# A change to a kernel

A Trainium2 kernel in raw Bass. Each change is traced through the code before it is run; then its result is given, and at the end why.

## The inputs

From the reference program:

~~~python
kernel_name = 'mk_recurrent_d1_jaxref_r4_81d2bf'
_drawn_inputs = setup_inputs
def setup_inputs(seed: int=0):
    np.random.seed(seed)
    _w = jnp.asarray
    def _L0_attn_setup():
        import jax, jax.numpy as jnp
        import numpy as np
        D_MODEL = 256
        NUM_HEADS = 16
        HEAD_DIM = D_MODEL // NUM_HEADS
        MAX_SEQ_LEN = 512
        def _rope_tables(seq_len, head_dim):
            inv_freq = 1.0 / 10000.0 ** (jnp.arange(0, head_dim, 2, dtype=jnp.float32) / head_dim)
            pos = jnp.arange(seq_len, dtype=jnp.float32)
            freqs = jnp.einsum('i,j->ij', pos, inv_freq)
            return (jnp.cos(freqs), jnp.sin(freqs))
        def _apply_rope(x, cos_half, sin_half):
            x_even = x[..., ::2]
            x_odd = x[..., 1::2]
            rot_even = x_even * cos_half - x_odd * sin_half
            rot_odd = x_even * sin_half + x_odd * cos_half
            return jnp.stack([rot_even, rot_odd], axis=-1).reshape(x.shape)
        key = jax.random.key(seed)
        ks = jax.random.split(key, 9)
        B, S = (2, 512)
        glorot = lambda k: jax.random.normal(k, (D_MODEL, D_MODEL), dtype=jnp.float32) * (1.0 / np.sqrt(D_MODEL))
        return {'x': jax.random.normal(ks[0], (B, S, D_MODEL), dtype=jnp.float32), 'wq': glorot(ks[1]), 'bq': jnp.zeros((D_MODEL,), jnp.float32), 'wk': glorot(ks[2]), 'bk': jnp.zeros((D_MODEL,), jnp.float32), 'wv': glorot(ks[3]), 'bv': jnp.zeros((D_MODEL,), jnp.float32), 'wo': glorot(ks[4]), 'bo': jnp.zeros((D_MODEL,), jnp.float32)}
    _L0_attn_in = _L0_attn_setup()
    def _L0_ffn_setup():
        import jax, jax.numpy as jnp
        import numpy as np
        DIM = 256
        HIDDEN = 768
        SCALE = 1.0 / 127.0
        def _dequant(w_int, dtype):
            return w_int.astype(dtype) * jnp.asarray(SCALE, dtype)
        key = jax.random.key(seed)
        k_x, k_g, k_u, k_d = jax.random.split(key, 4)
        x = jax.random.normal(k_x, (4, 512, DIM), dtype=jnp.float32)
        w_gate = jax.random.randint(k_g, (HIDDEN, DIM), -127, 128, dtype=jnp.int32)
        w_up = jax.random.randint(k_u, (HIDDEN, DIM), -127, 128, dtype=jnp.int32)
        w_down = jax.random.randint(k_d, (DIM, HIDDEN), -127, 128, dtype=jnp.int32)
        return {'x': x, 'w_gate': w_gate, 'w_up': w_up, 'w_down': w_down}
    _L0_ffn_in = _L0_ffn_setup()
    _d = {'L0_attn_x': _L0_attn_in['x'], 'L0_attn_wq': _L0_attn_in['wq'], 'L0_attn_bq': _L0_attn_in['bq'], 'L0_attn_wk': _L0_attn_in['wk'], 'L0_attn_bk': _L0_attn_in['bk'], 'L0_attn_wv': _L0_attn_in['wv'], 'L0_attn_bv': _L0_attn_in['bv'], 'L0_attn_wo': _L0_attn_in['wo'], 'L0_attn_bo': _L0_attn_in['bo'], 'L0_ffn_w_gate': _L0_ffn_in['w_gate'], 'L0_ffn_w_up': _L0_ffn_in['w_up'], 'L0_ffn_w_down': _L0_ffn_in['w_down']}
    _x0 = _d['L0_attn_x']
    _d['L0_attn_x'] = jax.random.normal(jax.random.fold_in(jax.random.key(seed), 1), (8, 512, 256), dtype=_x0.dtype)
    del _x0
    return _d
def setup_inputs(seed=0):
    import zlib
    import numpy as np
    out = dict(_drawn_inputs(seed))
    spreads = {'L0_attn_bq': (0.0, 0.1),
     'L0_attn_bk': (0.0, 0.1),
     'L0_attn_bv': (0.0, 0.1),
     'L0_attn_bo': (0.0, 0.1)}
    factors = {}
    for name, (base, spread) in spreads.items():
        noise = np.random.default_rng([zlib.crc32(name.encode()), seed]).standard_normal(out[name].shape)
        drawn = base * np.exp(spread * noise) if base else spread * noise
        out[name] = jnp.asarray(drawn.astype(out[name].dtype))
    for name, factor in factors.items():
        out[name] = (out[name] * factor).astype(out[name].dtype)
    return out
~~~

## The kernel

This version passes the check below. Parts that the changes do not touch are left out, as marked.

~~~python
from contextlib import ExitStack
import numpy as np
import concourse.bass as bass
from concourse import mybir
ALU = mybir.AluOpType
ACT = mybir.ActivationFunctionType
AX = mybir.AxisListType
F32 = mybir.dt.float32
F32R = mybir.dt.float32r
I32 = mybir.dt.int32
BF16 = mybir.dt.bfloat16
P = 128
BATCH, SEQ, DM = 8, 512, 256
HEADS, HD = 16, 16
HID = 768
TT = SEQ // P
KT = DM // P
HT = HID // P
PAIRS = HEADS // 2
GROUPS = HEADS // 4
ST = 4 * HD
VW = HD + 1
CHUNKS = 6
SLOTS = 5
WORK_BANKS, B_BANKS = 2, 3
QSCALE = float(HD) ** -0.5
WSCALE = 1.0 / 127.0
EPS = 1e-5
NEG = -1e9 / QSCALE
C_ID, C_MASK, C_COS, C_SIN = 0, P, P + SEQ, P + SEQ + TT * HD
C_ALL = C_SIN + TT * HD
def shape_constants():
    inv_freq = (np.float32(1.0) / np.float32(10000.0) ** (np.arange(0, HD, 2, dtype=np.float32) / np.float32(HD)))
    freqs = np.arange(SEQ, dtype=np.float32)[:, None] * inv_freq.astype(np.float32)[None, :]
    cos, sin = np.cos(freqs), np.sin(freqs)
    cos2 = np.repeat(cos, 2, axis=1)
    sin2 = np.stack([-sin, sin], axis=-1).reshape(SEQ, HD)
    by_tile = lambda t: t.reshape(TT, P, HD).transpose(1, 0, 2).reshape(P, TT * HD)
    mask = np.zeros((P, SEQ), np.float32)
    mask[:, SEQ - P:] = np.where(np.arange(P)[None, :] > np.arange(P)[:, None], NEG, 0.0)
    return np.concatenate([np.eye(P, dtype=np.float32), mask, by_tile(cos2), by_tile(sin2)], axis=1).astype(np.float32)
B_PARTS = [[(h, kt, col) for kt, col in part] for part in ([(0, 0)], [(1, 0), (3, 384)], [(2, 0)]) for h in range(2)]
A_PARTS = [[(h, TT - 1 - kt, col) for h, kt, col in part] for part in B_PARTS]
WIDTH = [SEQ, SEQ, SEQ, SEQ, SEQ // 2, SEQ // 2]
def slot_of(c):
    return (c, 0) if c < 4 else (4, (c - 4) * (SEQ // 2))
P_AT = [[next((slot_of(c)[0], slot_of(c)[1] + col) for c, parts in enumerate(B_PARTS) for hh, k, col in parts
              if (hh, k) == (h, kt)) for h in range(2)] for kt in range(TT)]
PV_ORDER = [0, 1, 3, 2]
WORK = {"T2": ("act", "q_st2_ready"), "T1q": ("act", "q_st_ready"), "T1k": ("act", "k_st_ready"),
        "XT": ("act", "xt_ready"), "QK": ("dve", "qk_ready"), "V": ("dve", "v_ready"), "ON": ("dve", "attn_ready"),
        "AT": ("act", "at_ready"), "OP": ("dve", "prod_ready"), "FT": ("dve", "res_ready"), "G": ("act", "gated"),
        "U": ("dve", "hid_ready"), "DN": ("act", "silu_ready"), "WT": ("act", "wt_ready")}
WT_USES = 11
AHEAD = {"B": 0, "T2": 1, "A": 2, "MX": 2, "T1q": 3, "T1k": 3, "HI": 4, "LO": 4}
STEP = ("PV2 B0 A0 + B1 T1q A1 + PV3 B2 A2 + HI B3 A3 + T1k PV0 B4 + A4 B5 T2 + LO A5 PV1 + MX").split()
STEP_PARTS = STEP.count("+")
def fillers(b, s):
    nb, pb = b + 1, b - 1
    ffn = lambda j: [("G", nb, j), ("U", nb, j)] + ([("HL", nb, j - 1)] if j else [])
    token_tile = lambda t: [("QK", nb, t), ("V", nb, t)] + [("ROPE", nb, 4 * t + k) for k in range(4)]
    return {
        0: [("LN", nb, 0), ("DN", b, 1), ("XT", nb, 0), ("XT", nb, 1)],
        1: token_tile(0) + [("ON", pb, 3)] + token_tile(1),
        2: [("AT", pb, 0), ("AT", pb, 1)] + token_tile(2),
        3: token_tile(3) + [("OP", pb, 0), ("OP", pb, 1), ("ON", b, 0)],
        4: [("FT", pb, 0), ("FT", pb, 1)] + ffn(0),
        5: [("ON", b, 1)] + ffn(1) + ffn(2),
        6: ffn(3) + ffn(4),
        7: [("ON", b, 2)] + ffn(5) + [("HL", nb, 5), ("DN", nb, 0)],
    }[s]
def steps(b):
    items = []
    for s in range(PAIRS):
        fill, at, plus = fillers(b, s), 0, 0
        for token in STEP:
            kind, c = (token[:-1], int(token[-1])) if token[0] in "ABP" else (token, None)
            if kind == "+":
                plus += 1
                upto = len(fill) * plus // STEP_PARTS
                items += fill[at:upto]
                at = upto
            elif kind == "PV":
                if (c < 2) == (s % 2 == 1):
                    g = (b * PAIRS + s - 1) // 2
                    items.append((kind, g // GROUPS, g % GROUPS * TT + c))
            else:
                n = b * PAIRS + s + AHEAD[kind]
                items.append((kind, n // PAIRS, n % PAIRS * (1 if c is None else CHUNKS) + (c or 0)))
    return items
def plan(b):
    items = [item for item in steps(b) if 0 <= item[1] < BATCH]
    if b < 0:
        at = items.index(("G", 0, 0))
        items = [("WQ", 0, 0)] + items[:at] + [("WT", 0, i) for i in range(WT_USES)] + [("FLAG", 0, 0)] + items[at:]
    return items
def epilogue_plan():
    b = BATCH - 1
    return [("PV", b, 14), ("PV", b, 15), ("ON", b, 3), ("AT", b, 0), ("AT", b, 1), ("OP", b, 0), ("OP", b, 1),
            ("FT", b, 0), ("FT", b, 1)]
class Bank:
    def __init__(self):
        self.of, full, kinds, seen = {}, {"act": 0, "dve": 0}, {}, {}
        for b in range(-1, BATCH + 1):
            segment = plan(b) if b < BATCH else epilogue_plan()
            places = [i for i in (steps(b) if 0 <= b < BATCH else segment) if i[0] in WORK]
            for item in segment:
                if item[0] in WORK:
                    kind, first = item[0], WORK[item[0]][0]
                    at = places.index(item) % WORK_BANKS
                    full[first] += 1
                    kinds[kind] = kinds.get(kind, 0) + 1
                    self.of[item] = (at, full[first], seen.get(at))
                    seen[at] = (kind, kinds[kind])
        middle = [i[0] for i in plan(2) if i[0] in WORK]
        self.full_per = {e: sum(WORK[k][0] == e for k in middle) for e in full}
        self.kind_per = {k: middle.count(k) for k in WORK}
        for one, two in zip(plan(1) + plan(2), plan(3) + plan(4)):
            if one[0] in WORK:
                a, b = self.of[one], self.of[two]
                assert a[0] == b[0] and b[1] - a[1] == 2 * self.full_per[WORK[one[0]][0]]
                assert a[2][0] == b[2][0] and b[2][1] - a[2][1] == 2 * self.kind_per[a[2][0]]
def build(nc, x, wq, bq, wk, bk, wv, bv, wo, bo, w_gate, w_up, w_down, consts, out):
    with ExitStack() as ctx:
        def sb(name, shape, dt):
            return ctx.enter_context(nc.sbuf_tensor(name, shape, dt))
        def sem(name):
            return ctx.enter_context(nc.semaphore(name))
        cst = sb("cst", [P, C_ALL], F32)
# ... lines 130 to 137 left out
        wgu_lo = sb("wgu_lo", [P, 2, KT, HID], F32R)
        wd_hi = sb("wd_hi", [P, HT, DM], F32R)
        wd_lo = sb("wd_lo", [P, HT, DM], F32R)
        xn = sb("xn", [P, TT, DM], F32)
        stats = sb("stats", [P, TT, 6], F32)
        mean_var = sb("mean_var", [P, TT, 2], F32)
        rstd = sb("rstd", [P, TT], F32)
# ... lines 145 to 147 left out
        qk_raw = sb("qk_raw", [P, 2, 2 * DM], F32)
        rope_b = sb("rope_b", [P, 2 * DM], F32)
        rot = sb("rot", [P, 2, TT, 2 * DM], F32)
        vals = sb("vals", [P, 2, TT, 288], F32)
        q_nat = sb("q_nat", [P, 4, TT, 2, ST], F32)
        k_nat = sb("k_nat", [P, 2, TT, 2, ST], F32)
# ... lines 154 to 157 left out
        masked = sb("masked", [P, 2, SEQ], BF16)
        probs = sb("probs", [P, 2 * SLOTS, SEQ], F32)
        o_t = sb("o_t", [P, SEQ], F32)
# ... lines 161 to 166 left out
        h_lo = sb("h_lo", [P, HT, SEQ], F32R)
        gate = sb("gate", [P, 2, KT, SEQ], F32)
        res = sb("res", [P, TT, DM], F32)
        lo_sq = sb("lo_sq", [P, 12], F32)
        flag_i = sb("flag_i", [P, 1], I32)
        w3_raw = rot[:, 0, :, :].rearrange("p t c -> p (t c)")[:, 0:KT * 3 * DM].rearrange("p (k c) -> p k c", k=KT)
        wo_raw = rot[:, 1, :, :].rearrange("p t c -> p (t c)")[:, 0:KT * DM].rearrange("p (k c) -> p k c", k=KT)
        w_nat = probs[:, 0:9, :].rearrange("p (w a) c -> p w (a c)", w=3)
        ps_a = [ctx.enter_context(nc.psum_tensor(f"ps_a{i}", [P, SEQ], F32)) for i in range(2)]
        ps_b = [ctx.enter_context(nc.psum_tensor(f"ps_b{i}", [P, SEQ], F32)) for i in range(B_BANKS)]
        ps_o = ctx.enter_context(nc.psum_tensor("ps_o", [P, SEQ], F32))
        ps_w = [ctx.enter_context(nc.psum_tensor(f"ps_w{i}", [P, SEQ], F32)) for i in range(WORK_BANKS)]
        const_in = sem("const_in"); w3_in = sem("w3_in"); ffn_w_in = sem("ffn_w_in"); x_in = sem("x_in")
        res_in = sem("res_in"); out_stored = sem("out_stored")
        full = {"act": sem("work_full_for_act"), "dve": sem("work_full_for_dve")}
        w3_hi_ready = sem("w3_hi_ready"); w3_ready = sem("w3_ready"); ffn_w_float = sem("ffn_w_float")
        wt_hi = sem("wt_hi"); wt_ready = sem("wt_ready"); lo_squares = sem("lo_squares"); lo_max = sem("lo_max"); flag_set = sem("flag_set")
        dve_passed = sem("dve_passed"); pool_passed = sem("pool_passed")
        zeroed = sem("zeroed"); half_set = sem("half_set")
        stats_ready = sem("stats_ready"); aggr_ready = sem("aggr_ready"); rstd_ready = sem("rstd_ready")
        xn_ready = sem("xn_ready")
        xt_hi_ready = sem("xt_hi_ready"); xt_ready = sem("xt_ready")
        qk_ready = sem("qk_ready"); v_ready = sem("v_ready"); rope_parts = sem("rope_parts"); rot_ready = sem("rot_ready")
        hi_ready = sem("hi_ready"); lo_ready = sem("lo_ready")
        q_st_ready = sem("q_st_ready"); k_st_ready = sem("k_st_ready"); q_st2_ready = sem("q_st2_ready")
        a_full = sem("a_full"); a_taken = sem("a_taken"); max_hi = sem("max_hi"); max_ready = sem("max_ready")
        b_full = sem("b_full"); exp_done = sem("exp_done"); masked_done = sem("masked_done")
        pv_done = sem("pv_done"); o_t_ready = sem("o_t_ready"); inv_ready = sem("inv_ready"); attn_ready = sem("attn_ready")
# ... lines 195 to 201 left out
        MIDDLE = (BATCH - 2) // 2
        def need(eng, s, value, per_batch, it, apart=None):
            if it is not None:
                assert value > 0
                wait = eng.wait_ge(s, it * (2 * per_batch) + value)
                if apart:
                    wait.then_inc(apart, 1)
            elif value > 0:
                eng.wait_ge(s, value)
        def run(eng, do):
            for item in plan(-1) + plan(0):
                do(item, None)
            with eng.Fori(0, MIDDLE) as it:
                for item in plan(1) + plan(2):
                    do(item, it)
            for item in plan(BATCH - 1) + epilogue_plan():
                do(item, None)
        def wait_full(eng, name, item, it):
            need(eng, full[name], bank.of[item][1], bank.full_per[name], it)
        def w_of(item):
            return ps_w[bank.of[item][0]]
        def wt_cols(i):
            return P * (2 if i < 8 and i % 2 else 4)
        def wt_view(gate_up, down, i):
            if i < 8:
                w, k, half = i // 4, i // 2 % 2, i % 2
                return gate_up[:, w, k, half * 512:half * 512 + wt_cols(i)]
            return down[:, 2 * (i - 8):2 * (i - 8) + 2, :].rearrange("p j d -> p (j d)")
        def tanh_at(b, j):
            return b * (HT + KT) + j + 1
        def rot_of(b, pair, which):
            c = which * DM + pair * 2 * HD
            return rot[:, b % 2, :, c:c + 2 * HD].rearrange("p t (h c) -> p t h c", h=2)
        CONST_LOADS = 1 + 3 + KT
        block = ctx.enter_context(nc.Block())
        @block.sync
        def _(sp):
            by_tile = lambda ap: ap.rearrange("(t p) d -> p t d", p=P)
            sp.dma_start(xn[:], by_tile(x[0])).then_inc(x_in, 16)
            for j, w in enumerate((wq, wk, wv)):
                sp.dma_start(w3_raw[:, :, j * DM:(j + 1) * DM], by_tile(w)).then_inc(w3_in, 16)
            sp.dma_start(wo_raw, by_tile(wo)).then_inc(w3_in, 16)
            sp.dma_start(cst[:], consts).then_inc(const_in, 16)
            for j, v in enumerate((bq, bk, bv)):
                sp.dma_start(bias3[:, j * DM:(j + 1) * DM],
                             v.rearrange("(a d) -> a d", a=1).broadcast_to([P, DM])).then_inc(const_in, 16)
            for k in range(KT):
                sp.dma_start(bo_col[:, k:k + 1], bo[k * P:(k + 1) * P].rearrange("(p a) -> p a", a=1)).then_inc(const_in, 16)
            for j, w in enumerate((w_gate, w_up)):
                sp.dma_start(w_nat[:, j, :].bitcast(I32).rearrange("p (t d) -> p t d", d=DM), by_tile(w)).then_inc(ffn_w_in, 16)
            sp.dma_start(w_nat[:, 2, :].bitcast(I32).rearrange("p (t d) -> p t d", d=HID), by_tile(w_down)).then_inc(ffn_w_in, 16)
            sp.dma_start(res[:], by_tile(x[0])).then_inc(res_in, 16)
            sp.wait_ge(xt_ready, KT)
            sp.dma_start(xn[:], by_tile(x[1])).then_inc(x_in, 16)
            with sp.Fori(1, BATCH - 1) as b:
                sp.wait_ge(xt_ready, b * KT + KT)
                sp.dma_start(xn[:], x[bass.ds(b + 1, 1), :, :].rearrange("a (t p) d -> p (a t) d", p=P)).then_inc(x_in, 16)
                sp.wait_ge(res_ready, b * 2)
                sp.dma_start(out[bass.ds(b - 1, 1), :, :].rearrange("a (t p) d -> p (a t) d", p=P), res[:]).then_inc(out_stored, 16)
                sp.wait_ge(out_stored, b * 16)
                sp.dma_start(res[:], x[bass.ds(b, 1), :, :].rearrange("a (t p) d -> p (a t) d", p=P)).then_inc(res_in, 16)
            for b in (BATCH - 2, BATCH - 1):
                sp.wait_ge(res_ready, (b + 1) * 2)
                sp.dma_start(by_tile(out[b]), res[:]).then_inc(out_stored, 16)
                sp.wait_ge(out_stored, (b + 1) * 16)
                if b + 1 < BATCH:
                    sp.dma_start(res[:], by_tile(x[b + 1])).then_inc(res_in, 16)
# ... lines 269 to 271 left out
            def take_bank(item, it):
                before = bank.of[item][2]
                if before:
                    need(pe, released[before[0]], before[1], bank.kind_per[before[0]], it)
                return w_of(item)
            def done(ins, item):
                ins.then_inc(full[WORK[item[0]][0]], 1)
            def group(dst, terms, middle=()):
                for i, (w, m) in enumerate(terms):
                    if middle and i == 1:
                        with pe.If(flag["has_lo"] > 0):
                            for wl, ml in middle:
                                pe.matmul(dst, wl, ml, start=False, stop=False)
                    last = pe.matmul(dst, w, m, start=(i == 0), stop=(i == len(terms) - 1))
                return last
# ... lines 287 to 424 left out
        def _(act):
            def do(item, it):
                kind, b, i = item
                n = b * PAIRS + i
                if kind == "WQ":
                    act.wait_ge(w3_in, 64)
                    nc.scalar.copy(w3_hi[:], w3_raw).then_inc(w3_hi_ready, 1)
                    nc.scalar.copy(wo_hi[:], wo_raw).then_inc(w3_hi_ready, 1)
                elif kind == "XT":
                    wait_full(act, "act", item, it)
                    nc.scalar.copy(xt_hi[:, i, :], w_of(item)[:, :]).then_inc(xt_hi_ready, 1)
                elif kind == "WT":
                    wait_full(act, "act", item, it)
                    nc.scalar.copy(wt_view(wgu_hi, wd_hi, i), w_of(item)[:, 0:wt_cols(i)]).then_inc(wt_hi, 1)
                elif kind in ("T1q", "T1k", "T2"):
                    wait_full(act, "act", item, it)
                    dst, ready = {"T1q": (q_st[:, i % 2, :], q_st_ready), "T1k": (k_st[:, i % 4, :], k_st_ready),
                                  "T2": (q_st2[:, i % 2, :], q_st2_ready)}[kind]
                    nc.scalar.copy(dst, w_of(item)[:, :]).then_inc(ready, 1)
                elif kind == "B":
                    pair, c = divmod(i, CHUNKS)
                    m = b * PAIRS * CHUNKS + i
                    need(act, b_full, m + 1, PAIRS * CHUNKS, it)
                    if pair % 2 == 0:
                        need(act, pv_done, TT * ((b * PAIRS + pair) // 2 - 1) + (1, 1, 3, 3, 4, 4)[c], TT * GROUPS, it)
                    slot, col = slot_of(c)
                    nc.scalar.activation(probs[:, (pair % 2) * SLOTS + slot, col:col + WIDTH[c]], ps_b[i % B_BANKS][:, 0:WIDTH[c]], ACT.Exp,
                                         scale=QSCALE).then_inc(exp_done, 1)
                elif kind == "PV" and i % TT == TT - 1:
                    need(act, pv_done, b * GROUPS * TT + i + 1, GROUPS * TT, it)
                    nc.scalar.copy(o_t[:, :], ps_o[:, :]).then_inc(o_t_ready, 1)
                elif kind == "AT":
                    wait_full(act, "act", item, it)
                    nc.scalar.copy(at_hi[:, i, :], w_of(item)[:, :]).then_inc(at_hi_ready, 1)
                elif kind == "G":
                    wait_full(act, "act", item, it)
                    if i >= 2:
                        need(act, h_ready, b * HT + i - 1, HT, it)
                    elif b:
                        need(act, silu_ready, b * KT, KT, it)
                    nc.scalar.activation(hid[:, i % 2, :], w_of(item)[:, :], ACT.Tanh,
                                         scale=0.5 * WSCALE).then_inc(tanh_ready, 1)
                elif kind == "HL":
                    need(act, hid_ready, b * HT + i + 1, HT, it)
                    nc.scalar.copy(h_hi[:, i, :], hid[:, i % 2, :]).then_inc(h_hi_ready, 1)
                elif kind == "DN":
                    wait_full(act, "act", item, it)
                    nc.scalar.activation(hid[:, i, :], w_of(item)[:, :], ACT.Tanh,
                                         scale=0.5 * WSCALE).then_inc(tanh_ready, 1)
            run(act, do)
        @block.vector
        def _(dve):
            def do(item, it):
                kind, b, i = item
                n = b * PAIRS + i
                if kind == "WQ":
                    nc.vector.memset(q_nat[:], 0.0).then_inc(zeroed, 1)
                    nc.vector.memset(k_nat[:], 1.0).then_inc(zeroed, 1)
                    nc.vector.memset(vals[:], 1.0).then_inc(zeroed, 1)
                    nc.vector.memset(lo_sq[:], 0.0).then_inc(zeroed, 1)
                    dve.wait_ge(w3_hi_ready, 2)
                    nc.vector.tensor_tensor(w3_lo[:], w3_raw, w3_hi[:].bitcast(F32), ALU.subtract).then_inc(w3_ready, 1)
                    nc.vector.tensor_tensor(wo_lo[:], wo_raw, wo_hi[:].bitcast(F32), ALU.subtract).then_inc(w3_ready, 1)
                    dve.wait_ge(ffn_w_in, 48)
                    for w in range(3):
                        nc.vector.tensor_copy(w_nat[:, w, :], w_nat[:, w, :].bitcast(I32)).then_inc(ffn_w_float, 1)
                    dve.wait_ge(const_in, 16 * CONST_LOADS)
                    dve.wait_ge(zeroed, 4)
                elif kind == "LN":
                    need(dve, x_in, 16 * (b + 1), 16, it)
                    need(dve, aggr_ready, TT * b, TT, it)
                    for tt in range(TT):
                        nc.vector.bn_stats(stats[:, tt, :], xn[:, tt, :]).then_inc(stats_ready, 1)
                    need(dve, stats_ready, TT * (b + 1), TT, it, apart=dve_passed)
                    for tt in range(TT):
                        nc.vector.bn_aggr(mean_var[:, tt, :], stats[:, tt, :]).then_inc(aggr_ready, 1)
                elif kind == "XT":
                    need(dve, xt_hi_ready, b * KT + i + 1, KT, it)
# ... lines 503 to 515 left out
                elif kind == "WT":
                    dve.wait_ge(wt_hi, i + 1)
                    hi, lo = wt_view(wgu_hi, wd_hi, i), wt_view(wgu_lo, wd_lo, i)
                    nc.vector.tensor_tensor(lo, w_of(item)[:, 0:wt_cols(i)], hi.bitcast(F32), ALU.subtract)\
                        .then_inc(wt_ready, 1)
                elif kind == "FLAG":
                    dve.wait_ge(wt_ready, WT_USES)
                    for w in range(WT_USES):
                        lo = wt_view(wgu_lo, wd_lo, w).bitcast(F32)
                        if w:
                            dve.wait_ge(lo_squares, w)
                        nc.vector.tensor_tensor_reduce(out=masked[:, 0, 0:wt_cols(w)], in0=lo, in1=lo, scale=1.0, scalar=0.0,
                                                       op0=ALU.mult, op1=ALU.max, accum_out=lo_sq[:, w:w + 1])\
                            .then_inc(lo_squares, 1)
                    dve.wait_ge(lo_squares, WT_USES)
                    nc.vector.tensor_reduce(lo_sq[:, 11:12], lo_sq[:, 0:WT_USES], AX.X, ALU.max).then_inc(lo_squares, 1)
                    dve.wait_ge(lo_max, 1)
                    nc.vector.tensor_scalar(flag_i[:], lo_sq[:, 0:1], 0.0, None, ALU.is_gt).then_inc(flag_set, 1)
                elif kind == "LO":
                    need(dve, hi_ready, 4 * (n + 1), 4 * PAIRS, it)
                    qn, kn = q_nat[:, i % 4, :, :, :], k_nat[:, i % 2, :, :, :]
                    nc.vector.tensor_tensor(qn[:, :, :, 2 * HD:3 * HD], rot_of(b, i, 0), qn[:, :, :, 0:HD], ALU.subtract)\
                        .then_inc(lo_ready, 1)
                    nc.vector.tensor_tensor(kn[:, :, :, HD:2 * HD], rot_of(b, i, 1), kn[:, :, :, 0:HD], ALU.subtract)\
                        .then_inc(lo_ready, 1)
                elif kind == "A":
                    pair, c = divmod(i, CHUNKS)
# ... lines 543 to 604 left out
        def _(pool):
            def do(item, it):
                kind, b, i = item
                n = b * PAIRS + i
                if kind == "WQ":
                    pool.wait_ge(const_in, 16 * CONST_LOADS)
                    nc.gpsimd.memset(minus_half[:], -0.5).then_inc(half_set, 1)
                    pool.wait_ge(half_set, 1)
                    pool.wait_ge(zeroed, 4)
                elif kind == "LN":
                    need(pool, xn_ready, TT * b, TT, it)
                    need(pool, aggr_ready, TT * (b + 1), TT, it, apart=pool_passed)
                    nc.gpsimd.tensor_scalar(rstd[:], mean_var[:, :, 1], EPS, None, ALU.add).then_inc(rstd_ready, 1)
                    need(pool, rstd_ready, 2 * b + 1, 2, it)
                    nc.gpsimd.tensor_tensor(rstd[:], rstd[:], minus_half[:], ALU.pow).then_inc(rstd_ready, 1)
                    need(pool, rstd_ready, 2 * b + 2, 2, it, apart=pool_passed)
                    for tt in range(TT):
                        nc.gpsimd.tensor_scalar(xn[:, tt, :], xn[:, tt, :], mean_var[:, tt, 0:1], rstd[:, tt:tt + 1],
                                                ALU.subtract, ALU.mult).then_inc(xn_ready, 1)
                elif kind == "ROPE":
                    t, part = divmod(i, 4)
                    src, dst = qk_raw[:, t % 2, :], rot[:, b % 2, t, :]
                    by_head = lambda ap: ap.rearrange("p (h c) -> p h c", c=HD)
                    by_two = lambda ap: ap.rearrange("p (h j e) -> p h j e", j=HD // 2, e=2)
                    cos = cst[:, C_COS + t * HD:C_COS + (t + 1) * HD].rearrange("p (a c) -> p a c", a=1).broadcast_to([P, 2 * HEADS, HD])
                    sin = cst[:, C_SIN + t * HD:C_SIN + (t + 1) * HD].rearrange("p (a j e) -> p a j e", a=1, e=2)\
                        .broadcast_to([P, 2 * HEADS, HD // 2, 2])
                    if part == 0:
                        need(pool, qk_ready, b * TT + t + 1, TT, it)
                        nc.gpsimd.tensor_tensor(by_head(dst), by_head(src), cos, ALU.mult).then_inc(rope_parts, 1)
                    elif part < 3:
                        e = part - 1
                        if e == 0:
                            need(pool, rot_ready, b * TT + t, TT, it)
                        nc.gpsimd.tensor_tensor(by_two(rope_b[:])[:, :, :, e], by_two(src)[:, :, :, 1 - e], sin[:, :, :, e],
                                                ALU.mult).then_inc(rope_parts, 1)
                    else:
                        need(pool, rope_parts, 3 * (b * TT + t + 1), 3 * TT, it)
                        nc.gpsimd.tensor_tensor(dst, dst, rope_b[:], ALU.add).then_inc(rot_ready, 1)
                elif kind == "HI":
                    need(pool, rot_ready, (b + 1) * TT, TT, it)
                    need(pool, q_st2_ready, n - 3, PAIRS, it)
                    need(pool, k_st_ready, n - 1, PAIRS, it, apart=pool_passed)
                    qn, kn = q_nat[:, i % 4], k_nat[:, i % 2]
                    for nat, which, places in ((qn, 0, (0, 1)), (kn, 1, (0, 2))):
                        for at in places:
                            nc.gpsimd.tensor_copy(nat[:, :, :, at * HD:(at + 1) * HD].bitcast(F32R), rot_of(b, i, which))\
                                .then_inc(hi_ready, 1)
                elif kind == "B":
                    pair, c = divmod(i, CHUNKS)
                    m = b * PAIRS * CHUNKS + i
# ... lines 656 to 666 left out
                    nc.gpsimd.affine_select(out=v, in_=v, compare_op=ALU.is_ge, fill=0.0, base=0, pattern=pattern,
                                            channel_multiplier=-1).then_inc(masked_done, 1)
                elif kind == "FLAG":
                    pool.wait_ge(lo_squares, WT_USES + 1)
                    nc.gpsimd.partition_all_reduce(lo_sq[:, 0:1], lo_sq[:, 11:12], P, bass.bass_isa.ReduceOp.max).then_inc(lo_max, 1)
            run(pool, do)
_INS = ["L0_attn_x", "L0_attn_wq", "L0_attn_bq", "L0_attn_wk", "L0_attn_bk", "L0_attn_wv", "L0_attn_bv", "L0_attn_wo",
        "L0_attn_bo", "L0_ffn_w_gate", "L0_ffn_w_up", "L0_ffn_w_down"]
def kernel(**inputs):
    import concourse.bacc as bacc
    from concourse.bass_utils import run_bass_kernel_spmd
    nc = bacc.Bacc("TRN2", target_bir_lowering=False, num_devices=1)
    arrays = {name: np.ascontiguousarray(inputs[name]) for name in _INS}
    arrays["shape_constants"] = shape_constants()
    args = [nc.dram_tensor(name, a.shape, mybir.dt.from_np(a.dtype), kind="ExternalInput").ap()
            for name, a in arrays.items()]
    result = nc.dram_tensor("result", (BATCH, SEQ, DM), F32, kind="ExternalOutput").ap()
    build(nc, *args, result)
    r = run_bass_kernel_spmd(nc, [arrays], core_ids=[0])
    return r.results[0]["result"]
~~~

## The check

Each version is built for the chip and then run in the instruction-level simulator with its race detector on. The run must end, and the outputs must be finite and agree with the reference within bounds. A version can fail by a data race, a semaphore race, a deadlock, NaN or inf, wrong values, a read of memory that it has not written, or a refusal by the build. The simulator fills memory that was never written with NaN and refuses most reads of bytes that still belong to an earlier tile.

## Change 1, to the kernel above

~~~diff
--- before.py
+++ after.py
@@ -22,7 +22,9 @@
 VW = HD + 1
 CHUNKS = 6
 SLOTS = 5
-WORK_BANKS, B_BANKS = 2, 3
+WEIGHTS_AT, WEIGHTS_STEP = 8, 2
+WORK_BANKS, B_BANKS = 3, 2
+HI_ENGINE = {"HIq": "act", "HIk": "pool"}
 QSCALE = float(HD) ** -0.5
 WSCALE = 1.0 / 127.0
 EPS = 1e-5
@@ -52,58 +54,46 @@
         "AT": ("act", "at_ready"), "OP": ("dve", "prod_ready"), "FT": ("dve", "res_ready"), "G": ("act", "gated"),
         "U": ("dve", "hid_ready"), "DN": ("act", "silu_ready"), "WT": ("act", "wt_ready")}
 WT_USES = 11
-AHEAD = {"B": 0, "T2": 1, "A": 2, "MX": 2, "T1q": 3, "T1k": 3, "HI": 4, "LO": 4}
-STEP = ("PV2 B0 A0 + B1 T1q A1 + PV3 B2 A2 + HI B3 A3 + T1k PV0 B4 + A4 B5 T2 + LO A5 PV1 + MX").split()
-STEP_PARTS = STEP.count("+")
-def fillers(b, s):
-    nb, pb = b + 1, b - 1
-    ffn = lambda j: [("G", nb, j), ("U", nb, j)] + ([("HL", nb, j - 1)] if j else [])
-    token_tile = lambda t: [("QK", nb, t), ("V", nb, t)] + [("ROPE", nb, 4 * t + k) for k in range(4)]
-    return {
-        0: [("LN", nb, 0), ("DN", b, 1), ("XT", nb, 0), ("XT", nb, 1)],
-        1: token_tile(0) + [("ON", pb, 3)] + token_tile(1),
-        2: [("AT", pb, 0), ("AT", pb, 1)] + token_tile(2),
-        3: token_tile(3) + [("OP", pb, 0), ("OP", pb, 1), ("ON", b, 0)],
-        4: [("FT", pb, 0), ("FT", pb, 1)] + ffn(0),
-        5: [("ON", b, 1)] + ffn(1) + ffn(2),
-        6: ffn(3) + ffn(4),
-        7: [("ON", b, 2)] + ffn(5) + [("HL", nb, 5), ("DN", nb, 0)],
-    }[s]
+AHEAD = {"B": -1, "T2": 0, "A": 1, "MX": 1, "T1q": 2, "T1k": 2, "HIq": 3, "HIk": 3, "LOq": 3, "LOk": 3}
+SCHEDULE = [line.split() for line in """
+B0 A0 B1 T1q A1 ST0> B2 RS0> A2 NM0> G5 HIq HIk B3 A3 NM1> U5 T1k PV12< B4 HL4 A4 NM2> B5 NM3> T2 HL5 LOq LOk A5 PV13< DN0 MX
+PV14< B0 A0 B1 T1q A1 DN1 PV15< B2 A2 HIq HIk B3 A3 ON2< T1k B4 A4 B5 T2 XT0> LOq LOk A5 XT1> MX
+B0 A0 QK0> B1 T1q A1 V0> ROPE0> B2 A2 ROPE1> ROPE2> HIq HIk B3 A3 ROPE3> ON3< T1k PV0 B4 QK1> V1> A4 B5 T2 ROPE4> ROPE5> LOq LOk A5 PV1 ROPE6> ROPE7> MX
+PV2 B0 A0 AT0< B1 T1q A1 AT1< PV3 B2 A2 QK2> HIq HIk B3 A3 V2> T1k B4 ROPE8> A4 B5 T2 ROPE9> LOq LOk A5 ROPE10> ROPE11> MX
+B0 A0 QK3> B1 T1q A1 V3> B2 A2 ROPE12> HIq HIk B3 A3 ROPE13> ROPE14> T1k PV4 B4 ROPE15> A4 B5 T2 OP0< LOq LOk A5 PV5 OP1< ON0 MX
+PV6 B0 A0 B1 T1q A1 FT0< PV7 B2 A2 HIq HIk B3 A3 FT1< T1k B4 A4 B5 T2 G0> LOq LOk A5 U0> MX
+B0 A0 ON1 B1 T1q A1 G1> B2 A2 U1> HIq HIk B3 A3 HL0> T1k PV8 B4 G2> A4 B5 T2 U2> LOq LOk A5 PV9 HL1> MX
+PV10 B0 A0 B1 T1q A1 G3> PV11 B2 A2 U3> HIq HIk B3 A3 HL2> T1k B4 G4> A4 B5 T2 U4> LOq LOk A5 HL3> MX
+""".strip().splitlines()]
 def steps(b):
     items = []
-    for s in range(PAIRS):
-        fill, at, plus = fillers(b, s), 0, 0
-        for token in STEP:
-            kind, c = (token[:-1], int(token[-1])) if token[0] in "ABP" else (token, None)
-            if kind == "+":
-                plus += 1
-                upto = len(fill) * plus // STEP_PARTS
-                items += fill[at:upto]
-                at = upto
-            elif kind == "PV":
-                if (c < 2) == (s % 2 == 1):
-                    g = (b * PAIRS + s - 1) // 2
-                    items.append((kind, g // GROUPS, g % GROUPS * TT + c))
+    for s, line in enumerate(SCHEDULE):
+        for token in line:
+            name = token.rstrip("<>")
+            kind = name.rstrip("0123456789") if name not in ("T1q", "T1k", "T2") else name
+            index = int(name[len(kind):] or 0)
+            if kind in AHEAD:
+                n = b * PAIRS + s + AHEAD[kind]
+                items.append((kind, n // PAIRS, n % PAIRS * (CHUNKS if kind in "AB" else 1) + index))
             else:
-                n = b * PAIRS + s + AHEAD[kind]
-                items.append((kind, n // PAIRS, n % PAIRS * (1 if c is None else CHUNKS) + (c or 0)))
+                items.append((kind, b + token.count(">") - token.count("<"), index))
     return items
 def plan(b):
     items = [item for item in steps(b) if 0 <= item[1] < BATCH]
     if b < 0:
-        at = items.index(("G", 0, 0))
-        items = [("WQ", 0, 0)] + items[:at] + [("WT", 0, i) for i in range(WT_USES)] + [("FLAG", 0, 0)] + items[at:]
+        weights = [("WT", 0, i) for i in range(WT_USES)] + [("FLAG", 0, 0)]
+        cut, end = items.index(("QK", 0, 0)), items.index(("G", 0, 0))
+        mixed = [("WC", 0, 0)] + items[cut:end]
+        for k, item in enumerate(weights):
+            mixed.insert(WEIGHTS_AT + (WEIGHTS_STEP + 1) * k, item)
+        items = [("WQ", 0, 0)] + items[:cut] + mixed + items[end:]
     return items
-def epilogue_plan():
-    b = BATCH - 1
-    return [("PV", b, 14), ("PV", b, 15), ("ON", b, 3), ("AT", b, 0), ("AT", b, 1), ("OP", b, 0), ("OP", b, 1),
-            ("FT", b, 0), ("FT", b, 1)]
 class Bank:
     def __init__(self):
         self.of, full, kinds, seen = {}, {"act": 0, "dve": 0}, {}, {}
         for b in range(-1, BATCH + 1):
-            segment = plan(b) if b < BATCH else epilogue_plan()
-            places = [i for i in (steps(b) if 0 <= b < BATCH else segment) if i[0] in WORK]
+            segment = plan(b)
+            places = [i for i in (steps(b) if b >= 0 else segment) if i[0] in WORK]
             for item in segment:
                 if item[0] in WORK:
                     kind, first = item[0], WORK[item[0]][0]
@@ -167,7 +157,7 @@
         h_lo = sb("h_lo", [P, HT, SEQ], F32R)
         gate = sb("gate", [P, 2, KT, SEQ], F32)
         res = sb("res", [P, TT, DM], F32)
-        lo_sq = sb("lo_sq", [P, 12], F32)
+        square = sb("square", [P, 4], F32)
         flag_i = sb("flag_i", [P, 1], I32)
         w3_raw = rot[:, 0, :, :].rearrange("p t c -> p (t c)")[:, 0:KT * 3 * DM].rearrange("p (k c) -> p k c", k=KT)
         wo_raw = rot[:, 1, :, :].rearrange("p t c -> p (t c)")[:, 0:KT * DM].rearrange("p (k c) -> p k c", k=KT)
@@ -180,14 +170,14 @@
         res_in = sem("res_in"); out_stored = sem("out_stored")
         full = {"act": sem("work_full_for_act"), "dve": sem("work_full_for_dve")}
         w3_hi_ready = sem("w3_hi_ready"); w3_ready = sem("w3_ready"); ffn_w_float = sem("ffn_w_float")
-        wt_hi = sem("wt_hi"); wt_ready = sem("wt_ready"); lo_squares = sem("lo_squares"); lo_max = sem("lo_max"); flag_set = sem("flag_set")
+        wt_hi = sem("wt_hi"); wt_ready = sem("wt_ready"); squares_max = sem("squares_max"); all_max = sem("all_max"); flag_set = sem("flag_set")
         dve_passed = sem("dve_passed"); pool_passed = sem("pool_passed")
         zeroed = sem("zeroed"); half_set = sem("half_set")
         stats_ready = sem("stats_ready"); aggr_ready = sem("aggr_ready"); rstd_ready = sem("rstd_ready")
         xn_ready = sem("xn_ready")
         xt_hi_ready = sem("xt_hi_ready"); xt_ready = sem("xt_ready")
         qk_ready = sem("qk_ready"); v_ready = sem("v_ready"); rope_parts = sem("rope_parts"); rot_ready = sem("rot_ready")
-        hi_ready = sem("hi_ready"); lo_ready = sem("lo_ready")
+        hi_q_ready = sem("hi_q_ready"); hi_k_ready = sem("hi_k_ready"); lo_ready = sem("lo_ready")
         q_st_ready = sem("q_st_ready"); k_st_ready = sem("k_st_ready"); q_st2_ready = sem("q_st2_ready")
         a_full = sem("a_full"); a_taken = sem("a_taken"); max_hi = sem("max_hi"); max_ready = sem("max_ready")
         b_full = sem("b_full"); exp_done = sem("exp_done"); masked_done = sem("masked_done")
@@ -214,7 +204,7 @@
             with eng.Fori(0, MIDDLE) as it:
                 for item in plan(1) + plan(2):
                     do(item, it)
-            for item in plan(BATCH - 1) + epilogue_plan():
+            for item in plan(BATCH - 1) + plan(BATCH):
                 do(item, None)
         def wait_full(eng, name, item, it):
             need(eng, full[name], bank.of[item][1], bank.full_per[name], it)
@@ -232,21 +222,55 @@
         def rot_of(b, pair, which):
             c = which * DM + pair * 2 * HD
             return rot[:, b % 2, :, c:c + 2 * HD].rearrange("p t (h c) -> p t h c", h=2)
+        def rotate(eng, tensor_tensor, item, it):
+            kind, b, i = item
+            t, part = divmod(i, 4)
+            src, dst = qk_raw[:, t % 2, :], rot[:, b % 2, t, :]
+            by_head = lambda ap: ap.rearrange("p (h c) -> p h c", c=HD)
+            by_two = lambda ap: ap.rearrange("p (h j e) -> p h j e", j=HD // 2, e=2)
+            cos = cst[:, C_COS + t * HD:C_COS + (t + 1) * HD].rearrange("p (a c) -> p a c", a=1).broadcast_to([P, 2 * HEADS, HD])
+            sin = cst[:, C_SIN + t * HD:C_SIN + (t + 1) * HD].rearrange("p (a j e) -> p a j e", a=1, e=2)\
+                .broadcast_to([P, 2 * HEADS, HD // 2, 2])
+            if part == 0:
+                need(eng, qk_ready, b * TT + t + 1, TT, it)
+                tensor_tensor(by_head(dst), by_head(src), cos, ALU.mult).then_inc(rope_parts, 1)
+            elif part < 3:
+                e = part - 1
+                if e == 0:
+                    need(eng, rot_ready, b * TT + t, TT, it)
+                tensor_tensor(by_two(rope_b[:])[:, :, :, e], by_two(src)[:, :, :, 1 - e], sin[:, :, :, e],
+                              ALU.mult).then_inc(rope_parts, 1)
+            else:
+                need(eng, rope_parts, 3 * (b * TT + t + 1), 3 * TT, it)
+                tensor_tensor(dst, dst, rope_b[:], ALU.add).then_inc(rot_ready, 1)
+        def high_parts(name, eng, copy, passed, item, it):
+            kind, b, i = item
+            if HI_ENGINE[kind] != name:
+                return
+            n = b * PAIRS + i
+            need(eng, rot_ready, (b + 1) * TT, TT, it)
+            if kind == "HIq":
+                need(eng, q_st2_ready, n - 3, PAIRS, it, apart=passed)
+            else:
+                need(eng, k_st_ready, n - 1, PAIRS, it, apart=passed)
+            nat, which, places, ready = (q_nat[:, i % 4], 0, (0, 1), hi_q_ready) if kind == "HIq" else (k_nat[:, i % 2], 1, (0, 2), hi_k_ready)
+            for at in places:
+                copy(nat[:, :, :, at * HD:(at + 1) * HD].bitcast(F32R), rot_of(b, i, which)).then_inc(ready, 1)
         CONST_LOADS = 1 + 3 + KT
         block = ctx.enter_context(nc.Block())
         @block.sync
         def _(sp):
             by_tile = lambda ap: ap.rearrange("(t p) d -> p t d", p=P)
             sp.dma_start(xn[:], by_tile(x[0])).then_inc(x_in, 16)
-            for j, w in enumerate((wq, wk, wv)):
-                sp.dma_start(w3_raw[:, :, j * DM:(j + 1) * DM], by_tile(w)).then_inc(w3_in, 16)
-            sp.dma_start(wo_raw, by_tile(wo)).then_inc(w3_in, 16)
             sp.dma_start(cst[:], consts).then_inc(const_in, 16)
             for j, v in enumerate((bq, bk, bv)):
                 sp.dma_start(bias3[:, j * DM:(j + 1) * DM],
                              v.rearrange("(a d) -> a d", a=1).broadcast_to([P, DM])).then_inc(const_in, 16)
             for k in range(KT):
                 sp.dma_start(bo_col[:, k:k + 1], bo[k * P:(k + 1) * P].rearrange("(p a) -> p a", a=1)).then_inc(const_in, 16)
+            for j, w in enumerate((wq, wk, wv)):
+                sp.dma_start(w3_raw[:, :, j * DM:(j + 1) * DM], by_tile(w)).then_inc(w3_in, 16)
+            sp.dma_start(wo_raw, by_tile(wo)).then_inc(w3_in, 16)
             for j, w in enumerate((w_gate, w_up)):
                 sp.dma_start(w_nat[:, j, :].bitcast(I32).rearrange("p (t d) -> p t d", d=DM), by_tile(w)).then_inc(ffn_w_in, 16)
             sp.dma_start(w_nat[:, 2, :].bitcast(I32).rearrange("p (t d) -> p t d", d=HID), by_tile(w_down)).then_inc(ffn_w_in, 16)
@@ -430,6 +454,10 @@
                     act.wait_ge(w3_in, 64)
                     nc.scalar.copy(w3_hi[:], w3_raw).then_inc(w3_hi_ready, 1)
                     nc.scalar.copy(wo_hi[:], wo_raw).then_inc(w3_hi_ready, 1)
+                elif kind == "WC":
+                    act.wait_ge(ffn_w_in, 48)
+                    for w in range(3):
+                        nc.scalar.copy(w_nat[:, w, :], w_nat[:, w, :].bitcast(I32)).then_inc(ffn_w_float, 1)
                 elif kind == "XT":
                     wait_full(act, "act", item, it)
                     nc.scalar.copy(xt_hi[:, i, :], w_of(item)[:, :]).then_inc(xt_hi_ready, 1)
@@ -441,6 +469,8 @@
                     dst, ready = {"T1q": (q_st[:, i % 2, :], q_st_ready), "T1k": (k_st[:, i % 4, :], k_st_ready),
                                   "T2": (q_st2[:, i % 2, :], q_st2_ready)}[kind]
                     nc.scalar.copy(dst, w_of(item)[:, :]).then_inc(ready, 1)
+                elif kind in ("HIq", "HIk"):
+                    high_parts("act", act, nc.scalar.copy, None, item, it)
                 elif kind == "B":
                     pair, c = divmod(i, CHUNKS)
                     m = b * PAIRS * CHUNKS + i
@@ -481,16 +511,27 @@
                     nc.vector.memset(q_nat[:], 0.0).then_inc(zeroed, 1)
                     nc.vector.memset(k_nat[:], 1.0).then_inc(zeroed, 1)
                     nc.vector.memset(vals[:], 1.0).then_inc(zeroed, 1)
-                    nc.vector.memset(lo_sq[:], 0.0).then_inc(zeroed, 1)
+                    nc.vector.memset(square[:], 0.0).then_inc(zeroed, 1)
+                    dve.wait_ge(const_in, 16 * CONST_LOADS)
+                    dve.wait_ge(zeroed, 4)
+                elif kind == "WC":
                     dve.wait_ge(w3_hi_ready, 2)
                     nc.vector.tensor_tensor(w3_lo[:], w3_raw, w3_hi[:].bitcast(F32), ALU.subtract).then_inc(w3_ready, 1)
                     nc.vector.tensor_tensor(wo_lo[:], wo_raw, wo_hi[:].bitcast(F32), ALU.subtract).then_inc(w3_ready, 1)
-                    dve.wait_ge(ffn_w_in, 48)
+                elif kind == "FLAG":
+                    dve.wait_ge(ffn_w_float, 3)
                     for w in range(3):
-                        nc.vector.tensor_copy(w_nat[:, w, :], w_nat[:, w, :].bitcast(I32)).then_inc(ffn_w_float, 1)
-                    dve.wait_ge(const_in, 16 * CONST_LOADS)
-                    dve.wait_ge(zeroed, 4)
-                elif kind == "LN":
+                        if w:
+                            dve.wait_ge(squares_max, w)
+                        nc.vector.tensor_tensor_reduce(out=h_lo[:, 0:3, :].rearrange("p j c -> p (j c)"),
+                                                       in0=w_nat[:, w, :], in1=w_nat[:, w, :], scale=1.0, scalar=0.0,
+                                                       op0=ALU.mult, op1=ALU.max, accum_out=square[:, w:w + 1])\
+                            .then_inc(squares_max, 1)
+                    dve.wait_ge(squares_max, 3)
+                    nc.vector.tensor_reduce(square[:, 3:4], square[:, 0:3], AX.X, ALU.max).then_inc(squares_max, 1)
+                    dve.wait_ge(all_max, 1)
+                    nc.vector.tensor_scalar(flag_i[:], square[:, 0:1], float(1 << 24), None, ALU.is_gt).then_inc(flag_set, 1)
+                elif kind == "ST":
                     need(dve, x_in, 16 * (b + 1), 16, it)
                     need(dve, aggr_ready, TT * b, TT, it)
                     for tt in range(TT):
@@ -518,24 +559,18 @@
                     hi, lo = wt_view(wgu_hi, wd_hi, i), wt_view(wgu_lo, wd_lo, i)
                     nc.vector.tensor_tensor(lo, w_of(item)[:, 0:wt_cols(i)], hi.bitcast(F32), ALU.subtract)\
                         .then_inc(wt_ready, 1)
-                elif kind == "FLAG":
-                    dve.wait_ge(wt_ready, WT_USES)
-                    for w in range(WT_USES):
-                        lo = wt_view(wgu_lo, wd_lo, w).bitcast(F32)
-                        if w:
-                            dve.wait_ge(lo_squares, w)
-                        nc.vector.tensor_tensor_reduce(out=masked[:, 0, 0:wt_cols(w)], in0=lo, in1=lo, scale=1.0, scalar=0.0,
-                                                       op0=ALU.mult, op1=ALU.max, accum_out=lo_sq[:, w:w + 1])\
-                            .then_inc(lo_squares, 1)
-                    dve.wait_ge(lo_squares, WT_USES)
-                    nc.vector.tensor_reduce(lo_sq[:, 11:12], lo_sq[:, 0:WT_USES], AX.X, ALU.max).then_inc(lo_squares, 1)
-                    dve.wait_ge(lo_max, 1)
-                    nc.vector.tensor_scalar(flag_i[:], lo_sq[:, 0:1], 0.0, None, ALU.is_gt).then_inc(flag_set, 1)
-                elif kind == "LO":
-                    need(dve, hi_ready, 4 * (n + 1), 4 * PAIRS, it)
-                    qn, kn = q_nat[:, i % 4, :, :, :], k_nat[:, i % 2, :, :, :]
+                elif kind == "ROPE" and b == 0:
+                    rotate(dve, nc.vector.tensor_tensor, item, it)
+                elif kind in ("HIq", "HIk"):
+                    high_parts("dve", dve, nc.vector.tensor_copy, dve_passed, item, it)
+                elif kind == "LOq":
+                    need(dve, hi_q_ready, 2 * (n + 1), 2 * PAIRS, it)
+                    qn = q_nat[:, i % 4, :, :, :]
                     nc.vector.tensor_tensor(qn[:, :, :, 2 * HD:3 * HD], rot_of(b, i, 0), qn[:, :, :, 0:HD], ALU.subtract)\
                         .then_inc(lo_ready, 1)
+                elif kind == "LOk":
+                    need(dve, hi_k_ready, 2 * (n + 1), 2 * PAIRS, it)
+                    kn = k_nat[:, i % 2, :, :, :]
                     nc.vector.tensor_tensor(kn[:, :, :, HD:2 * HD], rot_of(b, i, 1), kn[:, :, :, 0:HD], ALU.subtract)\
                         .then_inc(lo_ready, 1)
                 elif kind == "A":
@@ -611,45 +646,21 @@
                     nc.gpsimd.memset(minus_half[:], -0.5).then_inc(half_set, 1)
                     pool.wait_ge(half_set, 1)
                     pool.wait_ge(zeroed, 4)
-                elif kind == "LN":
+                elif kind == "RS":
                     need(pool, xn_ready, TT * b, TT, it)
                     need(pool, aggr_ready, TT * (b + 1), TT, it, apart=pool_passed)
                     nc.gpsimd.tensor_scalar(rstd[:], mean_var[:, :, 1], EPS, None, ALU.add).then_inc(rstd_ready, 1)
                     need(pool, rstd_ready, 2 * b + 1, 2, it)
                     nc.gpsimd.tensor_tensor(rstd[:], rstd[:], minus_half[:], ALU.pow).then_inc(rstd_ready, 1)
-                    need(pool, rstd_ready, 2 * b + 2, 2, it, apart=pool_passed)
-                    for tt in range(TT):
-                        nc.gpsimd.tensor_scalar(xn[:, tt, :], xn[:, tt, :], mean_var[:, tt, 0:1], rstd[:, tt:tt + 1],
-                                                ALU.subtract, ALU.mult).then_inc(xn_ready, 1)
-                elif kind == "ROPE":
-                    t, part = divmod(i, 4)
-                    src, dst = qk_raw[:, t % 2, :], rot[:, b % 2, t, :]
-                    by_head = lambda ap: ap.rearrange("p (h c) -> p h c", c=HD)
-                    by_two = lambda ap: ap.rearrange("p (h j e) -> p h j e", j=HD // 2, e=2)
-                    cos = cst[:, C_COS + t * HD:C_COS + (t + 1) * HD].rearrange("p (a c) -> p a c", a=1).broadcast_to([P, 2 * HEADS, HD])
-                    sin = cst[:, C_SIN + t * HD:C_SIN + (t + 1) * HD].rearrange("p (a j e) -> p a j e", a=1, e=2)\
-                        .broadcast_to([P, 2 * HEADS, HD // 2, 2])
-                    if part == 0:
-                        need(pool, qk_ready, b * TT + t + 1, TT, it)
-                        nc.gpsimd.tensor_tensor(by_head(dst), by_head(src), cos, ALU.mult).then_inc(rope_parts, 1)
-                    elif part < 3:
-                        e = part - 1
-                        if e == 0:
-                            need(pool, rot_ready, b * TT + t, TT, it)
-                        nc.gpsimd.tensor_tensor(by_two(rope_b[:])[:, :, :, e], by_two(src)[:, :, :, 1 - e], sin[:, :, :, e],
-                                                ALU.mult).then_inc(rope_parts, 1)
-                    else:
-                        need(pool, rope_parts, 3 * (b * TT + t + 1), 3 * TT, it)
-                        nc.gpsimd.tensor_tensor(dst, dst, rope_b[:], ALU.add).then_inc(rot_ready, 1)
-                elif kind == "HI":
-                    need(pool, rot_ready, (b + 1) * TT, TT, it)
-                    need(pool, q_st2_ready, n - 3, PAIRS, it)
-                    need(pool, k_st_ready, n - 1, PAIRS, it, apart=pool_passed)
-                    qn, kn = q_nat[:, i % 4], k_nat[:, i % 2]
-                    for nat, which, places in ((qn, 0, (0, 1)), (kn, 1, (0, 2))):
-                        for at in places:
-                            nc.gpsimd.tensor_copy(nat[:, :, :, at * HD:(at + 1) * HD].bitcast(F32R), rot_of(b, i, which))\
-                                .then_inc(hi_ready, 1)
+                elif kind == "NM":
+                    if i == 0:
+                        need(pool, rstd_ready, 2 * b + 2, 2, it, apart=pool_passed)
+                    nc.gpsimd.tensor_scalar(xn[:, i, :], xn[:, i, :], mean_var[:, i, 0:1], rstd[:, i:i + 1],
+                                            ALU.subtract, ALU.mult).then_inc(xn_ready, 1)
+                elif kind == "ROPE" and b > 0:
+                    rotate(pool, nc.gpsimd.tensor_tensor, item, it)
+                elif kind in ("HIq", "HIk"):
+                    high_parts("pool", pool, nc.gpsimd.tensor_copy, pool_passed, item, it)
                 elif kind == "B":
                     pair, c = divmod(i, CHUNKS)
                     m = b * PAIRS * CHUNKS + i
@@ -667,8 +678,8 @@
                     nc.gpsimd.affine_select(out=v, in_=v, compare_op=ALU.is_ge, fill=0.0, base=0, pattern=pattern,
                                             channel_multiplier=-1).then_inc(masked_done, 1)
                 elif kind == "FLAG":
-                    pool.wait_ge(lo_squares, WT_USES + 1)
-                    nc.gpsimd.partition_all_reduce(lo_sq[:, 0:1], lo_sq[:, 11:12], P, bass.bass_isa.ReduceOp.max).then_inc(lo_max, 1)
+                    pool.wait_ge(squares_max, 4)
+                    nc.gpsimd.partition_all_reduce(square[:, 0:1], square[:, 3:4], P, bass.bass_isa.ReduceOp.max).then_inc(all_max, 1)
             run(pool, do)
 _INS = ["L0_attn_x", "L0_attn_wq", "L0_attn_bq", "L0_attn_wk", "L0_attn_bk", "L0_attn_wv", "L0_attn_bv", "L0_attn_wo",
         "L0_attn_bo", "L0_ffn_w_gate", "L0_ffn_w_up", "L0_ffn_w_down"]
~~~

### Trace

1. Hunks in order.
- Constants: WORK_BANKS 2→3, B_BANKS 3→2, HI_ENGINE, WEIGHTS_AT/STEP.
- Schedule: AHEAD drops by one, STEP and fillers become the SCHEDULE table, and plan(-1) interleaves WC, WT and FLAG.
- epilogue_plan becomes plan(BATCH), and Bank's places follow.
- lo_sq [P,12] becomes square [P,4]; lo_squares and lo_max become squares_max and all_max; hi_ready splits into hi_q_ready and hi_k_ready.
- New helpers rotate and high_parts.
- sync: constant loads move ahead of the attention weights.
- act: WC converts w_nat; HIq is added.
- dve: WC computes w3_lo and wo_lo; FLAG squares w_nat into h_lo scratch; ST; ROPE for batch 0; LOq and LOk.
- pool: RS, NM, ROPE for b>0, HIk, and FLAG waiting for 4.

2. PSUM banks: 2 (ps_a) + 2 (ps_b) + 1 (ps_o) + 3 (ps_w) = 8, which fits exactly. B uses `ps_b[i % B_BANKS]`, and 48 chunks per batch divide by 2, so the parity holds over batches. Work banks restart per batch from `places`, and `seen` still records the true previous user. The two asserts compare plans 1+2 with 3+4. The take_bank wait takes its count from the same table.

3. plan(-1). HIq and HIk first appear at s=5 (n = -8+5+3 = 0), T1q at s=6, A at s=7. From QK0 to G0 there are 12+6+6 items plus HIq and HIk, so 26, and 27 with WC. Inserts go to 8, 11, 14 and so on; the last ones (38, 41) pass the end and append. FLAG thus stays behind all WT items and before G0. The lines where PE waits for w3_ready are left out. If that wait stood at WQ, it would block XT, because dve now does WC after XT; this stays open.

4. FLAG operands. `h_lo[:, 0:3, :]` flattens to 3*512 = 1536 columns, and `w_nat[:, w, :]` is also 3*512. `square` has columns 0..2 for the three maxima and 3 for their maximum; squares_max reaches 4, which is what pool awaits. The scratch h_lo is overwritten by HL only after dve has waited for 3. The threshold 2^24 on the square means |w| > 4096; the weights are at most 127, so the flag is 0, as the true low parts are zero. w_nat aliases probs: can exp for pair 0 overwrite it while dve is squaring? Exp awaits b_full, whose PE instructions stand after PE's FLAG item. PE's own flag_set wait is in lines left out, but the `has_lo` branch needs it.

5. Batch-0 rotation on dve. `need(eng, rot_ready, b * TT + t)` and the rope_parts waits are met by dve's own increments. Pool's first rope_parts increment for batch 1 follows qk_ready ≥ 5, which dve gives after its last wait of 12, so the two incrementers do not mix. rot[:,0] aliases w3_raw, last read by dve's WC, which precedes QK0 on dve, so ROPE0's qk_ready wait covers it, and act's reading is covered by `dve.wait_ge(w3_hi_ready, 2)`. The dve constants are awaited at WQ.

6. HIq on act. Does it overtake the memset of q_nat? It awaits rot_ready 4, which dve raises after `dve.wait_ge(zeroed, 4)`, so no. Reuse of slot i%4: q_st2_ready n-3 means T2 of n-4 was copied, hence PE's reads are over. HIk awaits k_st_ready n-1, so pair n-2 has left its slot. LOq and LOk await 2*(n+1) on their own semaphore, two copies each. These counts agree. Operand types are copies in SBUF, legal on both engines.

7. ST, RS, NM. mean_var is rewritten after x_in 16*(b+1), which follows xt_ready and so all NM of b-1. NM1..3 run after NM0's wait on the same engine. Closed.

8. probs reuse. Exp of an even pair awaits (1,1,3,3,4,4). Row 3 gives PV2 B0 B1 PV3 B2 B3 B4: B2 needs three PV, and PV2 is already issued; B4 needs four, and PV3 is issued. Row 1 gives PV14< B0 ... PV15< B2, the same pattern. No cycle here.

9. o_t, a single buffer `o_t = sb("o_t", [P, SEQ], F32)`. Act's whole PV branch is:
`elif kind == "PV" and i % TT == TT - 1:` / `need(act, pv_done, b * GROUPS * TT + i + 1, ...)` / `nc.scalar.copy(o_t[:, :], ps_o[:, :]).then_inc(o_t_ready, 1)`.
It awaits nothing that says the previous contents were consumed. It relies on PE issuing ON of group g-1 before the last PV of group g, so that pv_done covers the read. Does the new table keep that? Last PV and ON positions:
- group 0: PV3 in row 3, ON0 at the end of row 4; group 1's PV7 is in row 5. Kept.
- group 1: ON1 at the head of row 6; PV11 in row 7. Kept.
- group 2: PV11 in row 7; ON2< stands in row 1 of the next plan, after A3.
- group 3: PV15< stands in that same row 1, before B2, hence before ON2<.
So PE issues PV15 and then ON2. The old fillers had ("ON", b, 2) in step 7, with PV14 and PV15 in the next plan's step 0, ON2 first.

10. Is ON i group i? Old ON0 ran in step 3, right after PV3 in step 2 and before later groups existed, and there are four ON per batch with four o_t copies, so yes. The PE body of ON is left out, but o_t has no other consumer position in the schedule.

11. Follow row 1 of plan(1) for batch 0. PE finishes PV15 and pv_done reaches 16; act's wait of 16 passes and it copies group 3 over o_t. PE goes on with B2, A2, B3, A3 and ON2. Could anything between make PE wait for that copy, or act for ON2? B3 reuses the bank of B1, whose exp act finished before PV15; only B4 reuses B2's bank, and B4 comes after ON2. A2 and A3 hang on dve. ON2's natural wait is o_t_ready ≥ 3, met already by PV11. So act's write of o_t and PE's read for ON2 have no order. Engines are synchronised only by semaphores, as the Trainium skill's architecture page states. Even where the copy lands early, ON2 would take group 3's values as group 2's. The fault repeats for every batch, in the loop, in plan(7) and in plan(8).

12. Could a left-out PE wait hide it? A wait of PV15 for ON2's result would hang, since ON2 is later on the same queue; a wait of ON2 for o_t_ready 4 would give wrong values. Neither rescues group 2.

13. Forecast: the unordered o_t overwrite is met in plan(1), by every schedule, and the race detector should name it first. Wrong values would come only at the end. A hang from PE's unseen w3_ready wait remains a smaller possibility. The rest of the new accesses close.

Verdict before the run: it fails with a data race (chance of passing: 7 in 100).

### Result

The version failed with a data race.

~~~text
RaceCondition: Single-core race (core 0)
WRITE(o_t) without proper synchronization with prior op READ(o_t) which is PE instruction #649, but this WRITE is only synchronized with PE instructions through #640.
Prior Instruction I-1326 :  PE Matmult wait:S[silu_ready]>=R[PE_tmp_1323] out=[dt.float32@ps_w2_set:[[512, 128], [1, 128]]] in=[dt.float32@cst_set:[[768, 128], [1, 128]], dt.float32@o_t_set:[[512, 128], [1, 128]]] start_tensor_calc=True stop_tensor_calc=True is_transpose=True tile_size=(128, 128) tile_position=(0, 0) 
Current Instruction I-4067 : ACT TensorCopy wait:S[pv_done]>=R[Activation_tmp_4064] out=[dt.float32@o_t_set:[[512, 128], [1, 512]]] in=[dt.float32@ps_o_set:[[512, 128], [1, 512]]]  update:S[o_t_ready]++1
~~~

## Trying a fix

Steps 9 and 11 found this fault. PE #649 (I-1326) is an ON2 transpose reading `o_t`; ACT I-4067 is the group-3 copy, whose `pv_done` wait covers PE only through #640. `ON2<` must precede `PV15<`; placed after DN1, it keeps its work bank.

~~~diff
--- before.py
+++ after.py
@@ -58,5 +58,5 @@
 SCHEDULE = [line.split() for line in """
 B0 A0 B1 T1q A1 ST0> B2 RS0> A2 NM0> G5 HIq HIk B3 A3 NM1> U5 T1k PV12< B4 HL4 A4 NM2> B5 NM3> T2 HL5 LOq LOk A5 PV13< DN0 MX
-PV14< B0 A0 B1 T1q A1 DN1 PV15< B2 A2 HIq HIk B3 A3 ON2< T1k B4 A4 B5 T2 XT0> LOq LOk A5 XT1> MX
+PV14< B0 A0 B1 T1q A1 DN1 ON2< PV15< B2 A2 HIq HIk B3 A3 T1k B4 A4 B5 T2 XT0> LOq LOk A5 XT1> MX
 B0 A0 QK0> B1 T1q A1 V0> ROPE0> B2 A2 ROPE1> ROPE2> HIq HIk B3 A3 ROPE3> ON3< T1k PV0 B4 QK1> V1> A4 B5 T2 ROPE4> ROPE5> LOq LOk A5 PV1 ROPE6> ROPE7> MX
 PV2 B0 A0 AT0< B1 T1q A1 AT1< PV3 B2 A2 QK2> HIq HIk B3 A3 V2> T1k B4 ROPE8> A4 B5 T2 ROPE9> LOq LOk A5 ROPE10> ROPE11> MX
~~~

PE now issues ON2 before PV15, so the `pv_done` count that releases the group-3 copy also covers ON2's reads. Work order stays T1q, DN1, ON2, T1k, so bank places and counts are unchanged. ON2 needs only group 2's copy and DN0's release, both earlier, so no cycle appears. ON0, ON1 and ON3 already precede the next group's last PV. A later hidden race remains possible, but passing is likely. Chance of passing: 85 in 100.

The patched version passed the check.

The run confirms the forecast in the simulator; the patched version was not run on a chip. The patch cures the fault: one item moves and nothing of the change is undone. It gives up issuing PV15, B2, A2, B3 and A3 ahead of ON2. That "ON2 needs only group 2's copy and DN0's release" partly guesses at ON's left-out PE body.

## Why change 1 failed

A buffer that another engine reads may be refilled only after a wait that covers its last reader. The copy into `o_t` waits on `pv_done` alone, so its safety is a matter of PE's order: the ON of one group must stand before the last PV of the next. The old fillers kept this, with ("ON", b, 2) in step 7. The deciding rule, engines joined only by semaphores, stands in the architecture page of the Trainium skill. On a chip the copy could replace group 2's values before ON2 reads them, so harm is real (not run).

The trace in hindsight. The trace's forecast was right, and steps 9 and 11 decided it. Step 10 is false in "before later groups existed": in the old step 3, PV4 and PV5 of group 1 stand before ON0, the last filler; what holds is that ON0 precedes PV7. Step 3's doubt about PE's unseen w3_ready wait and step 4's about its flag wait rested on lines left out; the patched version, with those parts unchanged, shows no hang there in the simulator. Step 13's smaller possibility of a hang falls with it.

To carry over. When a schedule table is rewritten, list for each reused buffer the last reader of the old contents and the wait that frees the next writer, and check that the increment which that wait counts still comes after the reader has finished: by queue order, as for the matmuls here, or by a wait that joins the engines.
